# A change to a kernel

A Trainium2 kernel in Tile for eight cores. Each change is traced through the code before it is run; then its result is given, and at the end why.

## The inputs

From the reference program:

~~~python
kernel_name = 'mk_flamingo_gated_d1_seqx_r4_1efb4c'
~~~

The reference program's inputs, by name, type and shape, before any split over the cores:

~~~text
x: bfloat16 [8, 256, 512]
ctx_512: bfloat16 [8, 256, 128]
g_xattn: bfloat16 [1]
g_ffn: bfloat16 [1]
L0_xattn_q_norm_w: bfloat16 [512]
L0_xattn_k_norm_w: bfloat16 [128]
L0_xattn_w_out: bfloat16 [512, 512]
L0_ffn_A: bfloat16 [64, 16, 512]
L0_ffn_B: bfloat16 [64, 512, 16]
L0_ffn_W: bfloat16 [512, 512]
L0_ffn_bias: bfloat16 [512]
~~~

## The kernel

This version passes the check below.

~~~python
import contextlib
import math
import numpy as np
import ml_dtypes
import concourse.bass as bass
import concourse.tile as tile
from concourse import mybir
from concourse.libnrt import PhysicalAddress, get_dma_mask_from_physical, logical_to_physical_core_id
BF = mybir.dt.bfloat16
F16 = mybir.dt.float16
F32 = mybir.dt.float32
ALU = mybir.AluOpType
ACTF = mybir.ActivationFunctionType
ENG = mybir.EngineType
T = 256
C = 512
NT = 2
HD = 32
EPS = 1e-5
def input_shard_spec():
    ax = ("core_a", "core_b", "hbm")
    return {"x": (ax, None, None), "ctx_512": (ax, None, None)}
def _consts():
    inv = 1.0 / 10000.0 ** (np.arange(0, HD, 2, dtype=np.float32) / HD)
    fr = np.outer(np.arange(T, dtype=np.float32), inv)
    emb = np.concatenate([fr, fr], -1)
    cos, sin = np.cos(emb), np.sin(emb)
    sgn = np.concatenate([-np.ones(16), np.ones(16)])
    sin = sin * sgn[None]
    cos = cos.reshape(NT, 128, HD).transpose(1, 0, 2).reshape(128, NT * HD)
    sin = sin.reshape(NT, 128, HD).transpose(1, 0, 2).reshape(128, NT * HD)
    p = np.arange(128)
    ident = np.eye(128)
    bd = (p[:, None] // 64 == p[None, :] // 64) / 16.0
    ff = (p[:, None] % 64 == np.arange(64)[None, :]) * 1.0
    cm = (p[None, :] >= p[:, None]) * 1.0
    parts = dict(cm=cm, cos=cos, sin=sin, ident=ident, bd=bd, ff=ff)
    off, o = {}, 0
    for k, v in parts.items():
        off[k] = (o, v.shape[1])
        o += v.shape[1]
    arr = np.concatenate(list(parts.values()), 1).astype(ml_dtypes.bfloat16)
    return arr, off
def kernel(tc, ins, outs):
    nc = tc.nc
    x, ctx = ins["x"], ins["ctx_512"]
    wo_d, A_d, B_d, W_d = (ins[k][:] for k in ("L0_xattn_w_out", "L0_ffn_A", "L0_ffn_B", "L0_ffn_W"))
    out = outs[0][:]
    carr, coff = _consts()
    cdram = nc.inline_tensor(carr)
    with contextlib.ExitStack() as st:
        sb = st.enter_context(tc.sbuf_pool(name="sb", bufs=1))
        wk = st.enter_context(tc.sbuf_pool(name="wk", bufs=2))
        big = st.enter_context(tc.psum_pool(name="big", bufs=2))
        one = st.enter_context(tc.psum_pool(name="one", bufs=4))
        x_sb = sb.tile([128, NT, C], BF, name="x_sb")
        cst = sb.tile([128, carr.shape[1]], BF, name="cst")
        ctx_sb = sb.tile([128, NT, 128], BF, name="ctx_sb")
        qw = sb.tile([128, C], BF, name="qw")
        kw = sb.tile([128, 128], BF, name="kw")
        g2 = sb.tile([128, 2], BF, name="g2")
        bias_b = sb.tile([128, C], BF, name="bias_b")
        w_sb = sb.tile([128, 4, C], BF, name="w_sb")
        wo_sb = sb.tile([128, 4, C], BF, name="wo_sb")
        A_sb = sb.tile([128, 8, C], BF, name="A_sb")
        B_sb = sb.tile([128, 8200], BF, name="B_sb")
        mine = [sb.tile([128, C], BF, name=f"mine{t}") for t in range(NT)]
        recv = [sb.tile([128, 8, n], BF, name=f"recv{i}") for i, n in enumerate((512, 256, 256))]
        outv = out.rearrange("r (t p) c -> p r t c", p=128)
        st.enter_context(tc.manual_schedule())
        xv = x[0].rearrange("(t p) c -> p t c", p=128)
        nc.sync.dma_start(out=x_sb[:, 0], in_=xv[:, 0])
        nc.scalar.dma_start(out=cst[:], in_=cdram[:, :])
        nc.sync.dma_start(out=ctx_sb[:], in_=ctx[0].rearrange("(t p) c -> p t c", p=128))
        nc.scalar.dma_start(out=kw[:], in_=ins["L0_xattn_k_norm_w"][:].partition_broadcast(128))
        nc.sync.dma_start(out=qw[:], in_=ins["L0_xattn_q_norm_w"][:].partition_broadcast(128))
        nc.sync.dma_start(out=x_sb[:, 1], in_=xv[:, 1])
        nc.scalar.dma_start(out=g2[:, 0:1], in_=ins["g_xattn"][:].partition_broadcast(128))
        nc.scalar.dma_start(out=g2[:, 1:2], in_=ins["g_ffn"][:].partition_broadcast(128))
        nc.sync.dma_start(out=wo_sb[:], in_=wo_d.rearrange("(a p) e -> p a e", p=128))
        Av = A_d.rearrange("a (rh r8) h -> rh a r8 h", rh=2)
        nc.sync.dma_start(out=A_sb[0:64], in_=Av[0])
        nc.sync.dma_start(out=A_sb[64:128], in_=Av[1])
        nc.sync.dma_start(out=w_sb[:], in_=W_d.rearrange("(a p) e -> p a e", p=128))
        nc.sync.dma_start(out=bias_b[:], in_=ins["L0_ffn_bias"][:].partition_broadcast(128))
        Bv = B_d.rearrange("a j r -> a (j r)")
        nc.sync.dma_start(out=B_sb[0:64, 8:8200], in_=Bv)
        nc.sync.dma_start(out=B_sb[64:128, 0:8192], in_=Bv)
        def cc(name):
            o, n = coff[name]
            return cst[:, o : o + n]
        ident, bd, ff = cc("ident"), cc("bd"), cc("ff")
        cosv = cc("cos").rearrange("p (t d) -> p t d", t=NT)
        sinv = cc("sin").rearrange("p (t d) -> p t d", t=NT)
        nc.scalar.preload_act_table_set("exp_and_others")
        zz = sb.tile([128, 512], BF, name="zz")
        nc.vector.memset(zz[:], 0.0)
        npw = sb.tile([128, 3], F32, name="npw")
        nc.gpsimd.memset(npw[:, 0:2], -0.5)
        nc.gpsimd.memset(npw[:, 2:3], -1.0)
        id16 = sb.tile([128, 128], F16, name="id16")
        krz = sb.tile([128, NT, 4, 128], BF, name="krz")
        vau = sb.tile([128, NT, 4, 34], BF, name="vau")
        nc.gpsimd.memset(krz[:], 0.0)
        nc.gpsimd.memset(vau[:, :, :, 32:34], 1.0)
        ssq = sb.tile([128, NT], F32, name="ssq")
        junk = sb.tile([128, 128], BF, name="junk")
        rk = sb.tile([128, NT], F32, name="rk")
        SC = 1.0 / math.sqrt(HD)
        def warm(n):
            ps = one.tile([128, 512], F32, name="tp")
            for _ in range(n):
                nc.tensor.matmul(ps[:], zz[:, 0:128], zz[:], start=True, stop=True)
        def flat(ap):
            n = len(ap.shape)
            return ap if n == 2 else ap.rearrange("p a b -> p (a b)") if n == 3 else ap.rearrange("p a b c -> p (a b c)")
        def power(dst, src, a, b):
            nc.gpsimd.tensor_scalar(dst, src, a, b, ALU.mult, ALU.add)
            nc.gpsimd.tensor_tensor(dst, dst, npw[:, 0 : dst.shape[1]], ALU.pow)
        def rot(dst, src, sn, nh):
            v = lambda a: a.rearrange("p h (s d) -> p h s d", s=2)
            for s in range(2):
                nc.vector.tensor_tensor(
                    v(dst)[:, :, s, :], v(src)[:, :, 1 - s, :], sn[:, s * 16 : s * 16 + 16].unsqueeze(1).broadcast_to([128, nh, 16]), ALU.mult
                )
        kn = sb.tile([128, NT, 4, 32], BF, name="kn")
        k1 = sb.tile([128, NT, 4, 32], BF, name="k1")
        k2 = sb.tile([128, NT, 4, 32], BF, name="k2")
        kTz = sb.tile([128, NT, 4, 128], BF, name="kTz")
        def k_path():
            nc.vector.tensor_tensor(
                kn[:].rearrange("p t a b -> p t (a b)"), ctx_sb[:], kw[:].unsqueeze(1).broadcast_to([128, NT, 128]), ALU.mult
            )
            nc.vector.tensor_tensor(k1[:], kn[:], cosv.unsqueeze(2).broadcast_to([128, NT, 4, HD]), ALU.mult)
            v = lambda a: a[:].rearrange("p t c (s d) -> p t c s d", s=2)
            for s in range(2):
                nc.vector.tensor_tensor(
                    v(k2)[:, :, :, s, :],
                    v(kn)[:, :, :, 1 - s, :],
                    sinv[:, :, s * 16 : s * 16 + 16].unsqueeze(2).broadcast_to([128, NT, 4, 16]),
                    ALU.mult,
                )
            for t in range(NT):
                kout = krz[:, t].rearrange("p a b -> p (a b)").rearrange("p (x d) -> p x d", d=32)[:, 0:16:5, :]
                nc.vector.tensor_tensor(kout, k1[:, t], k2[:, t], ALU.add)
        def k_T():
            ps = one.tile([128, 1024], BF, name="tp")
            for t in range(NT):
                for c in range(4):
                    nc.tensor.transpose(ps[:, (t * 4 + c) * 128 : (t * 4 + c) * 128 + 128], krz[:, t, c, :], ident)
            for t in range(NT):
                nc.scalar.copy(kTz[:, t].rearrange("p a b -> p (a b)"), ps[:, t * 512 : t * 512 + 512])
        qT = sb.tile([128, NT, 4, 128], BF, name="qT")
        qr_ = {}
        st_ = {}
        def q_stats(t):
            st6 = wk.tile([128, 6], F32, name="st6")
            mv_ = wk.tile([128, 2], F32, name="mv_")
            r = wk.tile([128, 1], F32, name="r")
            nc.vector.bn_stats(st6[:], x_sb[:, t, :])
            nc.vector.bn_aggr(mv_[:], st6[:])
            power(r[:], mv_[:, 1:2], 1.0 + EPS, EPS * EPS)
            st_[t] = dict(mv_=mv_, r=r)
        def q_scales(t):
            d = st_[t]
            rr = wk.tile([128, 1], F32, name="rr")
            er = wk.tile([128, 1], F32, name="er")
            nc.gpsimd.tensor_scalar(rr[:], d["r"][:], 16.0, None, ALU.min)
            nc.gpsimd.tensor_scalar(er[:], rr[:], rr[:], EPS, ALU.mult, ALU.mult)
            d.update(rr=rr, er=er)
        def q_norm(t):
            d = st_[t]
            q = wk.tile([128, 16, HD], BF, name="q")
            f = q[:].rearrange("p h d -> p (h d)")
            if t == 0:
                nc.vector.tensor_scalar(f, x_sb[:, t, :], d["mv_"][:, 0:1], d["r"][:], ALU.subtract, ALU.mult)
            else:
                mr = wk.tile([128, 1], F32, name="mr")
                nc.gpsimd.tensor_scalar(mr[:], d["mv_"][:, 0:1], d["r"][:], -1.0, ALU.mult, ALU.mult)
                nc.scalar.activation(f, x_sb[:, t, :], ACTF.Identity, scale=d["r"][:], bias=mr[:])
            d["q"] = q
        def q_rope(t):
            q = st_[t]["q"]
            qn = wk.tile([128, 16, HD], BF, name="qn")
            q1 = wk.tile([128, 16, HD], BF, name="q1")
            q2 = wk.tile([128, 16, HD], BF, name="q2")
            qr = wk.tile([128, C], BF, name="qr")
            f = lambda a: a[:].rearrange("p h d -> p (h d)")
            nc.vector.tensor_tensor(f(qn), f(q), qw[:], ALU.mult)
            nc.vector.tensor_tensor(q1[:], qn[:], cosv[:, t, :].unsqueeze(1).broadcast_to([128, 16, HD]), ALU.mult)
            rot(q2[:], qn[:], sinv[:, t], 16)
            vin = lambda a: a[:].rearrange("p (c n) d -> p c n d", c=4)
            vout = qr[:].rearrange("p (n c d) -> p c n d", c=4, n=4)
            nc.vector.tensor_tensor(vout, vin(q1), vin(q2), ALU.add)
            qr_[t] = qr
        def q_T(t):
            ps = one.tile([128, 1024], BF, name="tp")
            for n in range(4):
                nc.tensor.transpose(ps[:, n * 128 : n * 128 + 128], qr_[t][:, n * 128 : n * 128 + 128], ident)
            nc.scalar.copy(qT[:, t].rearrange("p n q -> p (n q)"), ps[:, 0:512])
        tg = sb.tile([128, 2], F32, name="tg")
        def tanh_g(i):
            s = tg[:, i : i + 1]
            nc.scalar.activation(s, g2[:, i : i + 1], ACTF.Exp, scale=2.0)
            nc.gpsimd.tensor_scalar(s, s, 1.0, None, ALU.add)
            nc.gpsimd.tensor_tensor(s, s, npw[:, 2:3], ALU.pow)
            nc.gpsimd.tensor_scalar(s, s, -2.0, 1.0, ALU.mult, ALU.add)
        woT = sb.tile([128, 4, C], BF, name="woT")
        AT = sb.tile([128, 4, 8, 128], BF, name="AT")
        WT = sb.tile([128, 4, C], BF, name="WT")
        tgb = sb.tile([128, C], F32, name="tgb")
        def tr_sq(src, k2, evac):
            ps = one.tile([128, 1024], BF, name="tp")
            for k in range(2):
                for jc in range(4):
                    nc.tensor.transpose(
                        ps[:, k * 512 + jc * 128 : k * 512 + jc * 128 + 128], src[:, jc, (k2 * 2 + k) * 128 : (k2 * 2 + k) * 128 + 128], ident
                    )
            evac(ps)
        def wo_T(k2):
            def evac(ps):
                dst = woT[:, k2 * 2 : k2 * 2 + 2, :].rearrange("p a b -> p (a b)")
                if k2 == 0:
                    nc.scalar.activation(dst, ps[:], ACTF.Copy, scale=tg[:, 0:1])
                else:
                    nc.vector.tensor_scalar(dst, ps[:], tg[:, 0:1], None, ALU.mult)
            tr_sq(wo_sb, k2, evac)
        def W_T(k2):
            tr_sq(w_sb, k2, lambda ps: nc.vector.tensor_copy(WT[:, k2 * 2 : k2 * 2 + 2, :].rearrange("p a b -> p (a b)"), ps[:]))
        def A_T(hc, eng):
            ps = one.tile([128, 1024], BF, name="tp")
            for r8 in range(8):
                nc.tensor.transpose(ps[:, r8 * 128 : r8 * 128 + 128], A_sb[:, r8, hc * 128 : hc * 128 + 128], ident)
            dst = AT[:, hc].rearrange("p a b -> p (a b)")
            if eng == "v":
                nc.vector.tensor_copy(dst, ps[:])
            else:
                nc.scalar.copy(dst, ps[:])
        PT = sb.tile([128, 3, 4, 4, 128], BF, name="PT")
        def S_pair(t, kt, cp):
            u = t + kt
            ps = big.tile([128, 2, 512], F32, name="big")
            for k in range(2):
                c = cp * 2 + k
                nc.tensor.matmul(ps[:, k], kTz[:, kt, c, :], qT[:, t, :, :], start=True, stop=True)
            dst = PT[:, u, cp * 2 : cp * 2 + 2]
            nc.scalar.activation(dst.rearrange("p a n q -> p (a n q)"), flat(ps[:]), ACTF.Exp, scale=rk[:, kt : kt + 1])
            if kt == t:
                nc.vector.tensor_tensor(PT[:, u, cp * 2 + 1], PT[:, u, cp * 2 + 1], cc("cm").unsqueeze(1).broadcast_to([128, 4, 128]), ALU.mult)
                for k in range(1):
                    d = PT[:, u, cp * 2 + k]
                    nc.gpsimd.affine_select(d, d, [[0, 4], [1, 128]], ALU.is_ge, 0.0, base=0, channel_multiplier=-1)
        X_ = {}
        def PV(t):
            pso = [one.tile([128, 8, 64], F32, name="tp") for _ in range(2)]
            for h in range(16):
                c, n = divmod(h, 4)
                for kt in range(t + 1):
                    nc.tensor.matmul(
                        pso[h // 8][:, h % 8, 0:33], PT[:, t + kt, c, n, :], vau[:, kt, c, 0:33], start=kt == 0, stop=kt == t, skip_group_check=True
                    )
            O = wk.tile([128, 16, HD], BF, name="O")
            rs = wk.tile([128, 16, 1], F32, name="rs")
            for b in range(2):
                nc.vector.reciprocal(rs[:, b * 8 : b * 8 + 8], pso[b][:, :, 32:33])
                nc.vector.tensor_tensor(
                    O[:, b * 8 : b * 8 + 8, :], pso[b][:, :, 0:32], rs[:, b * 8 : b * 8 + 8].broadcast_to([128, 8, HD]), ALU.mult
                )
            ps = one.tile([128, 1024], BF, name="tp")
            for i in range(4):
                nc.tensor.transpose(ps[:, i * 128 : i * 128 + 128], O[:, i * 4 : i * 4 + 4, :].rearrange("p h d -> p (h d)"), ident)
            OT = wk.tile([128, 4, 128], BF, name="OT")
            nc.vector.tensor_copy(flat(OT[:]), ps[:, 0:512])
            X_[t] = dict(OT=OT)
        def outproj(t):
            d = X_[t]
            psX = one.tile([128, 512], F32, name="tp")
            for i in range(4):
                nc.tensor.matmul(psX[:], d["OT"][:, i, :], woT[:, i, :], start=i == 0, stop=i == 3)
            x2 = wk.tile([128, C], F32, name="x2")
            s2 = wk.tile([128, 1], F32, name="s2")
            nc.vector.scalar_tensor_tensor(x2[:], psX[:], 1.0, x_sb[:, t, :], ALU.mult, ALU.add, accum_out=s2[:])
            s2r = wk.tile([128, 1], F32, name="s2r")
            rr = st_[t]["rr"]
            nc.vector.tensor_scalar(s2r[:], s2[:], rr[:], 1.0 / 512, ALU.mult, ALU.mult)
            xc = wk.tile([128, C], F16, name="xc")
            nc.vector.tensor_scalar(xc[:], x2[:], rr[:], s2r[:], ALU.mult, ALU.subtract)
            x2b = wk.tile([128, C], F32, name="x2b")
            if t == 0:
                nc.gpsimd.tensor_scalar(tgb[:], bias_b[:], tg[:, 1:2], None, ALU.mult)
            nc.gpsimd.tensor_tensor(x2b[:], x2[:], tgb[:], ALU.add)
            ps = one.tile([128, 1024], F16, name="tp")
            for hc in range(4):
                nc.tensor.transpose(ps[:, hc * 128 : hc * 128 + 128], xc[:, hc * 128 : hc * 128 + 128], id16[:])
            xT = wk.tile([128, 4, 128], F16, name="xT")
            nc.vector.tensor_copy(flat(xT[:]), ps[:, 0:512])
            d.update(x2b=x2b, xT=xT, xc=xc)
        def r2_path(t):
            d = X_[t]
            r2 = wk.tile([128, 1], F32, name="r2")
            junk2 = wk.tile([128, C], BF, name="junk2")
            nc.scalar.activation(junk2[:], d["xc"][:], ACTF.Square, accum_out=r2[:])
            power(r2[:], r2[:], 1.0 / 512, st_[t]["er"][:])
            nc.gpsimd.tensor_tensor(r2[:], r2[:], tg[:, 1:2], ALU.mult)
            d["r2"] = r2
        def vecs(t):
            d = X_[t]
            psV = big.tile([128, 8, 128], F32, name="big")
            sq = wk.tile([128, 8, 128], BF, name="sq")
            vb = wk.tile([128, 8, 128], BF, name="vb")
            for r8 in range(8):
                for hc in range(4):
                    nc.tensor.matmul(psV[:, r8, :], AT[:, hc, r8, :], d["xT"][:, hc, :], start=hc == 0, stop=hc == 3, skip_group_check=True)
                if r8 % 4 == 3:
                    g = slice(r8 - 3, r8 + 1)
                    nc.scalar.activation(flat(sq[:, g]), flat(psV[:, g]), ACTF.Square)
            nc.scalar.copy(flat(vb[:]), flat(psV[:]))
            d.update(sq=sq, vb=vb)
        def route(t):
            d = X_[t]
            psN = one.tile([128, 64], F32, name="tp")
            for r8 in range(8):
                nc.tensor.matmul(psN[:], d["sq"][:, r8, :], ff, start=r8 == 0, stop=r8 == 7)
            top = wk.tile([128, 8], F32, name="top")
            nc.vector.max(top[:], psN[:])
            mask = wk.tile([128, 2, 64], BF, name="mask")
            nc.vector.tensor_scalar(mask[:], psN[:].unsqueeze(1).broadcast_to([128, 2, 64]), top[:, 3:4], None, ALU.is_ge)
            psM = one.tile([128, 128], BF, name="tp")
            nc.tensor.transpose(psM[:], mask[:].rearrange("p a b -> p (a b)"), ident)
            mE = wk.tile([128, 128], BF, name="mE")
            nc.vector.tensor_copy(mE[:], psM[:])
            d["mE"] = mE
            mv = wk.tile([128, 8, 128], BF, name="mv")
            for k in range(2):
                g = slice(k * 4, k * 4 + 4)
                nc.vector.tensor_tensor(mv[:, g], d["vb"][:, g], mE[:].unsqueeze(1).broadcast_to([128, 4, 128]), ALU.mult)
            d["mv"] = mv
        def base(t, halves):
            d = X_[t]
            d["psF"] = {}
            for h0, h1 in halves:
                psF = one.tile([128, 512], F32, name="tp")
                for hc in range(4):
                    nc.tensor.matmul(psF[:, h0:h1], d["xT"][:, hc, :], WT[:, hc, h0:h1], start=hc == 0, stop=False)
                d["psF"][h0] = psF
        Bs = B_sb[:, 8:8200].rearrange("p (j r) -> p j r", r=16)
        def expand(t):
            d = X_[t]
            psE = big.tile([128, 8, 128], F32, name="big")
            ub = wk.tile([128, 4, 128], BF, name="ub")
            u = wk.tile([128, 8, 128], BF, name="u")
            for k in range(2):
                g = slice(k * 4, k * 4 + 4)
                nc.tensor.matmul(psE[:, g, :], bd, d["mv"][:, g, :])
            nc.scalar.copy(flat(ub[:]), flat(psE[:, 4:8]))
            for k in range(2):
                g = slice(k * 4, k * 4 + 4)
                src = ub[:] if k else psE[:, g]
                nc.vector.tensor_tensor(u[:, g], src, d["mE"][:].unsqueeze(1).broadcast_to([128, 4, 128]), ALU.mult)
            d["u"] = u
        def delta(t, h0, h1):
            d = X_[t]
            for r8 in range(8):
                nc.tensor.matmul(d["psF"][h0][:, h0:h1], d["u"][:, r8, :], Bs[:, h0:h1, r8], start=False, stop=r8 == 7)
        def final(t, h0, h1):
            d = X_[t]
            nc.vector.scalar_tensor_tensor(mine[t][:, h0:h1], d["psF"][h0][:, h0:h1], d["r2"][:], d["x2b"][:, h0:h1], ALU.mult, ALU.add)
        def gather(col, sends, recvs):
            for arm in tc.SwitchCoreId([ENG.Pool, ENG.SP], n=128):
                rank = arm.logical % 8
                dst_phys = logical_to_physical_core_id(arm.logical - rank, arm.node_id_4, trn_type="TRN2")
                pa = PhysicalAddress.from_phys(dst_phys, node_id=arm.node_id_4)
                mask_ = get_dma_mask_from_physical(arm.pa.phys, dst_phys)
                if rank != 0:
                    eng = [e for e in range(16) if mask_ >> e & 1]
                    for s, t, h0, h1 in sends:
                        col.remote_dma(
                            recv[s][:, rank],
                            mine[t][:, h0:h1],
                            remote_sem=col.sems[s],
                            pid=pa.pnc,
                            routing_id=pa.rid,
                            dma_engine_mask=sum(1 << e for e in eng[:8]),
                        )
                else:
                    for s, t, h0, h1 in sends:
                        col.wait_entry_barrier(synchronizes=[recv[s][:]])
                        nc.sync.dma_start(out=outv[:, 0, t, h0:h1], in_=mine[t][:, h0:h1])
                    for s, t, h0, h1 in recvs:
                        col.wait_inc(col.sems[s], 7 * 8, acquire=[recv[s][:]])
                        nc.sync.dma_start(out=outv[:, 1:8, t, h0:h1], in_=recv[s][:, 1:8])
        pieces = [(0, 0, 0, 512), (1, 1, 0, 256), (2, 1, 256, 512)]
        with tc.collective(replica_groups=[list(range(8))], shared_outs=[r[:] for r in recv], sems=3) as col:
            warm(8)
            q_stats(0)
            k_path()
            nc.vector.tensor_copy(id16[:], ident)
            for t in range(NT):
                nc.scalar.activation(junk[:], ctx_sb[:, t, :], ACTF.Square, accum_out=ssq[:, t : t + 1])
            power(rk[:], ssq[:], 32.0 / 128, 32 * EPS)
            k_T()
            warm(3)
            q_norm(0)
            q_rope(0)
            q_stats(1)
            q_norm(1)
            q_T(0)
            tanh_g(0)
            tanh_g(1)
            for t in range(NT):
                nc.gpsimd.tensor_copy(vau[:, t, :, 0:32], ctx_sb[:, t, :].rearrange("p (c d) -> p c d", d=HD))
            wo_T(0)
            q_rope(1)
            S_pair(0, 0, 0)
            S_pair(0, 0, 1)
            q_T(1)
            wo_T(1)
            A_T(0, "v")
            for t in range(NT):
                q_scales(t)
            S_pair(1, 0, 0)
            PV(0)
            A_T(1, "v")
            S_pair(1, 0, 1)
            outproj(0)
            A_T(2, "s")
            A_T(3, "v")
            S_pair(1, 1, 0)
            vecs(0)
            S_pair(1, 1, 1)
            W_T(0)
            W_T(1)
            r2_path(0)
            route(0)
            PV(1)
            base(0, [(0, 512)])
            expand(0)
            outproj(1)
            delta(0, 0, 512)
            final(0, 0, 512)
            gather(col, pieces[:1], [])
            vecs(1)
            r2_path(1)
            base(1, [(0, 256), (256, 512)])
            route(1)
            expand(1)
            delta(1, 0, 256)
            final(1, 0, 256)
            gather(col, pieces[1:2], pieces[:1])
            delta(1, 256, 512)
            final(1, 256, 512)
            gather(col, pieces[2:], pieces[1:])
~~~

## The check

Each version is built for the chip and then run in the instruction-level simulator with its race detector on. The run must end, and the outputs must be finite and agree with the reference within bounds. A version can fail by a data race, a semaphore race, a deadlock, NaN or inf, wrong values, a read of memory that it has not written, or a refusal by the build. The simulator fills memory that was never written with NaN and refuses most reads of bytes that still belong to an earlier tile. Tile gives a tile its slot at its first write; tiles of one tag take their slots in the order in which the code first writes them, while other ready work may be reordered; a deadlock over slots is found when the kernel is built.

## Change 1, to the kernel above

~~~diff
--- before.py
+++ after.py
@@ -220,7 +220,7 @@
         def wo_T(k2):
             def evac(ps):
                 dst = woT[:, k2 * 2 : k2 * 2 + 2, :].rearrange("p a b -> p (a b)")
-                if k2 == 0:
+                if False:
                     nc.scalar.activation(dst, ps[:], ACTF.Copy, scale=tg[:, 0:1])
                 else:
                     nc.vector.tensor_scalar(dst, ps[:], tg[:, 0:1], None, ALU.mult)
@@ -403,50 +403,51 @@
             q_norm(0)
             q_rope(0)
             q_stats(1)
+            q_T(0)
             q_norm(1)
-            q_T(0)
+            S_pair(0, 0, 0)
+            S_pair(0, 0, 1)
+            q_rope(1)
             tanh_g(0)
             tanh_g(1)
+            wo_T(0)
             for t in range(NT):
                 nc.gpsimd.tensor_copy(vau[:, t, :, 0:32], ctx_sb[:, t, :].rearrange("p (c d) -> p c d", d=HD))
-            wo_T(0)
-            q_rope(1)
-            S_pair(0, 0, 0)
-            S_pair(0, 0, 1)
             q_T(1)
             wo_T(1)
+            for t in range(NT):
+                q_scales(t)
             A_T(0, "v")
-            for t in range(NT):
-                q_scales(t)
             S_pair(1, 0, 0)
             PV(0)
+            S_pair(1, 0, 1)
             A_T(1, "v")
-            S_pair(1, 0, 1)
             outproj(0)
+            S_pair(1, 1, 0)
             A_T(2, "s")
             A_T(3, "v")
-            S_pair(1, 1, 0)
+            S_pair(1, 1, 1)
             vecs(0)
-            S_pair(1, 1, 1)
+            PV(1)
             W_T(0)
-            W_T(1)
             r2_path(0)
             route(0)
-            PV(1)
+            outproj(1)
+            W_T(1)
             base(0, [(0, 512)])
             expand(0)
-            outproj(1)
+            vecs(1)
             delta(0, 0, 512)
             final(0, 0, 512)
             gather(col, pieces[:1], [])
-            vecs(1)
             r2_path(1)
             base(1, [(0, 256), (256, 512)])
             route(1)
             expand(1)
+            gather(col, [], pieces[:1])
             delta(1, 0, 256)
             final(1, 0, 256)
-            gather(col, pieces[1:2], pieces[:1])
+            gather(col, pieces[1:2], [])
             delta(1, 256, 512)
             final(1, 256, 512)
             gather(col, pieces[2:], pieces[1:])
~~~

### Trace

1. Hunks, in order.
 - `if False:` in `evac`: `woT[:, 0:2]` is now written by VectorE `tensor_scalar` from a "tp" PSUM tile, not by ScalarE.
 - `q_T(0)` moves above `q_norm(1)`. `S_pair(0,0,*)` and `q_rope(1)` move above `tanh_g`. `wo_T(0)` moves below `tanh_g`. This touches "tp", "big", `qT`, `PT`, `tg` and `woT`.
 - `q_scales` moves before `A_T(0)`. `S_pair(1,0,1)`, `S_pair(1,1,0)` and `S_pair(1,1,1)` move earlier. `PV(1)` precedes `W_T(0)`, `outproj(1)` precedes `base(0)`, `W_T(1)` follows `outproj(1)`, and `vecs(1)` precedes `delta(0)`. This touches "tp", "big" and the wk tags.
 - The second gather splits: `gather(col, [], pieces[:1])` comes before `delta(1,0,256)`, and `gather(col, pieces[1:2], [])` after `final(1,0,256)`. This touches `sems[0]`, `recv[0]` and `recv[1]`.

2. Is the operand of `nc.vector.tensor_scalar(dst, ps[:], tg[:, 0:1], None, ALU.mult)` legal for k2=0? The input is bf16 PSUM and the scalar is a [128,1] F32 SBUF column. The output is bf16 in SBUF. The Trainium skill's PSUM page lets VectorE read any dtype at an element-aligned address, and only one tensor input is in PSUM. `tg[:,0]` is finished by `tanh_g(0)`, which still stands above `wo_T(0)`. Legal and defined.

3. Early q/S order. `q_T(0)` reads `qr_[0]`, set by `q_rope(0)` two calls earlier. `S_pair(0,0,0)` reads `kTz` (from `k_T`), `qT[:,0]` (from `q_T(0)`) and `rk` (from `power`); all precede it. `q_rope(1)` reads `st_[1]["q"]`, set by `q_norm(1)`, and `q_T(1)` follows it. Both `vau` copies remain before `PV(0)`. No name is read before it is set.

4. Middle order. `PV(0)` reads `PT[:,0]`, masked in the earlier S pairs. `PV(1)` reads u=1 and u=2: `S_pair(1,0,0)`, `(1,0,1)`, `(1,1,0)` and `(1,1,1)` all stand above it. `outproj(0)` needs `woT` from both `wo_T` calls and `rr` from `q_scales`: present. `outproj(1)` needs `OT` of `PV(1)`, and `tgb`, written by `outproj(0)`: present. `vecs(0)` needs all four `A_T`: present. `base(0)` needs both halves of `WT`; `W_T(1)` is just above. `vecs(1)` needs `xT` of `outproj(1)`: present.

5. Can "tp" (4 slots) deadlock? Sequence: warm, k_T, warm, q_T0 | wo_T0, q_T1, wo_T1, A_T0 | PV0's pso, pso, ps, A_T1 | psX, ps, A_T2, A_T3 | PV1's pso, pso, ps, W_T0 | psN, psM, psX, ps | W_T1, psF(0), then psF(1) twice | psN, psM. Every tile except psF is drained inside its own function. psF(0) is drained by `final(0, 0, 512)`, before `base(1)` writes. In `route(1)` two psF tiles plus psN and psM make four. Does one need the slot of a tile drained later? The tiles four back from psN and psM are W_T1 and psF(0), both finished. No cycle.

6. "big" (2 slots): six S pairs, then psV(0), psE(0), psV(1), psE(1). psV(1) takes psV(0)'s slot, whose last read is the `vb` copy in `vecs(0)`. psE(1) takes the slot of psE(0), last read by the `u` multiplies and `ub` copy of `expand(0)`. Both readers come earlier in the code. wk tags hold two slots and see at most t=0 and t=1, so moving `vecs(1)` before `delta(0)` evicts nothing: `u`, `sq`, `vb` and `x2b` keep both copies.

7. Does the split gather make a cycle across cores? Rank 0: barrier on `recv[0]`, copy out; then `wait_inc(col.sems[0], 7 * 8)`; then barrier on `recv[1]`, copy; then barrier on `recv[2]`, copy, waits on `sems[1]` and `sems[2]`. Ranks 1–7 send piece 0 in the first gather, and their middle gather issues nothing. Total for `sems[0]`: 7 senders × 8 engines = 56, met once. Those sends rest on `final(0)` and piece 0's barrier, passed earlier on rank 0, so no send is held by the new wait. `recv[1]`'s barrier now follows a wait that needs only piece 0.

8. Is Pool or SP work needed later by rank 0 caught behind the early wait? `r2_path(1)`, the `x2b` add and the masks stand above it; `delta` and `final` use TensorE and VectorE. A stall there costs time only. Semaphores stay one per piece, and `acquire=[recv[s][:]]` still precedes the copy. Whether the builder objects to an arm with no instructions is not printed; the Trainium skill does not say.

9. Forecast: all reads follow their writers, slots drain in order, and semaphore totals are unchanged. The riskiest new access is rank 0's earlier read of `recv[0]`, closed by `col.wait_inc(col.sems[s], 7 * 8, acquire=[recv[s][:]])`. The leftover risk is the empty arm. A pass is expected.

Verdict before the run: it passes the check (chance of passing: 88 in 100).

### Result

The version passed the check.

## Why change 1 passed

A near version read memory that it had not written, or went out of bounds:

~~~text
concourse.bass_interp.WorkerFailure: Worker process crashed during simulation: 1 (exit code 1), 2 (exit code 1), 3 (exit code 1), 4 (exit code 1), 5 (exit code 1), 6 (exit code 1), 7 (exit code 1), 8 (exit code 1)
Worker 1 raised RuntimeError: Attempt to read data for sbuf tensor tg_159 (id: 35) accessed memory that's uninitialized
(The other workers' errors are in this exception's `raised`, and on stderr.)
~~~

From that version to this one:

~~~diff
--- before.py
+++ after.py
@@ -221,5 +221,5 @@
             def evac(ps):
                 dst = woT[:, k2 * 2 : k2 * 2 + 2, :].rearrange("p a b -> p (a b)")
-                if k2 == 0:
+                if False:
                     nc.scalar.activation(dst, ps[:], ACTF.Copy, scale=tg[:, 0:1])
                 else:
@@ -409,7 +409,7 @@
             S_pair(0, 0, 1)
             q_rope(1)
-            wo_T(0)
             tanh_g(0)
             tanh_g(1)
+            wo_T(0)
             for t in range(NT):
                 nc.gpsimd.tensor_copy(vau[:, t, :, 0:32], ctx_sb[:, t, :].rearrange("p (c d) -> p c d", d=HD))
~~~

The repair moves `wo_T(0)` below the calls that write `tg`, and that order is where this version could most easily have broken. `wo_T(0)` scales by `tg[:, 0:1]`, and `tanh_g(0)` is the only writer of that column. In the passing version `tanh_g(0)` and `tanh_g(1)` stand directly above `wo_T(0)`, so Tile sees the writes first and orders the read after them.

The near version had `wo_T(0)` above both. Its message, "sbuf tensor tg_159 (id: 35) accessed memory that's uninitialized", matches that order. The message names no instruction, but in the near version the `wo_T(0)` evacuation is the only read of `tg` that the code places above `tanh_g(0)`. Tile tracks dependencies in the order of the code, so a read traced before its first write has no writer to wait for.

Changing `if k2 == 0:` to `if False:` only moves the read from ScalarE to VectorE. Both branches read `tg[:, 0:1]`, so that hunk alone would likely not have cured the fault (not run).

The split gather holds as well. `wait_inc` by default only declares a count, and the copy reading `recv[0]` waits for 7 × 8 = 56 through `acquire=[recv[s][:]]`.

On a chip. No chip run of this version is shown, and a pass in the simulator leaves that open.

The trace in hindsight. The forecast was right. Step 2 decided it: `tg` is written above `wo_T(0)`.

Step 1 is false in "`wo_T(0)` moves below `tanh_g`": it was already below, and it moves above the `vau` copies.

Step 7 is false in "`recv[1]`'s barrier now follows a wait": `wait_inc` executes nothing by default, so that call holds no barrier; the copy reading `recv[0]` waits. Step 8's "early wait" rests on the same error: any stall there is that copy's, on the sync queue, and not the call's.

The counts recount: four "tp" slots, two "big" slots after six S pairs, 56 increments. The result settles step 8's doubt about the build: arms that issue nothing were accepted in `gather(col, [], pieces[:1])`.

When calls that share a small scale tile are reordered, check that the call writing it, here `tanh_g(0)`, still stands above every reader, here `wo_T(0)` and `wo_T(1)`, whichever engine does the read.
